# A change to a kernel

A Trainium2 kernel in raw Bass. Each change is traced through the code before it is run; then its result is given, and at the end why.

## The inputs

From the reference program:

~~~python
kernel_name = 'mk_conv_preact_d2_conv_nchw256_r2_909901'
_drawn_inputs = setup_inputs
def setup_inputs(seed: int=0):
    np.random.seed(seed)
    _w = jnp.asarray
    def _rec_inputs():
        import jax
        import jax.numpy as jnp
        _gk = jax.random.key(seed)
        x = -0.000125 + 0.9999 * jax.random.normal(jax.random.fold_in(_gk, 1), (2, 128, 128, 128), jnp.float32)
        return x
    x = _rec_inputs()
    def _L0_conv_setup():
        import jax, jax.numpy as jnp
        import numpy as np
        DIM = 128
        NUM_HEADS = 16
        WS = 8
        key = jax.random.key(seed)
        ks = jax.random.split(key, 6)
        B, C, H, W = (2, DIM, 128, 128)
        std = 1.0 / np.sqrt(C)
        x = jax.random.normal(ks[0], (B, C, H, W), dtype=jnp.float32)
        ac_w = jax.random.normal(ks[1], (C,), dtype=jnp.float32) * std
        ac_b = jax.random.normal(ks[2], (C,), dtype=jnp.float32) * 0.01
        qkv_w = jax.random.normal(ks[3], (3 * C, C), dtype=jnp.float32) * std
        proj_w = jax.random.normal(ks[4], (C, C), dtype=jnp.float32) * std
        proj_b = jax.random.normal(ks[5], (C,), dtype=jnp.float32) * 0.01
        return {'x': x, 'ac_w': ac_w, 'ac_b': ac_b, 'qkv_w': qkv_w, 'proj_w': proj_w, 'proj_b': proj_b}
    _L0_conv_all = _L0_conv_setup()
    _L0_conv_in = {k: v for k, v in _L0_conv_all.items() if k in ('ac_w', 'ac_b', 'qkv_w', 'proj_w', 'proj_b')}
    del _L0_conv_all
    def _L1_conv_setup():
        import jax, jax.numpy as jnp
        import numpy as np
        key = jax.random.key(seed)
        k1, k2, k3 = jax.random.split(key, 3)
        B, C, H, Wd = (16, 128, 56, 56)
        inp = jax.random.normal(k1, (B, C, H, Wd), dtype=jnp.float32)
        W = jax.random.normal(k2, (C, C, 3, 3), dtype=jnp.float32) / np.sqrt(C * 9)
        bias = jax.random.uniform(k3, (C, 1, 1), dtype=jnp.float32)
        return {'inp': inp, 'W': W, 'bias': bias}
    _L1_conv_all = _L1_conv_setup()
    _L1_conv_in = {k: v for k, v in _L1_conv_all.items() if k in ('W', 'bias')}
    del _L1_conv_all
    return {'x': x, 'L0_conv_ac_w': _L0_conv_in['ac_w'], 'L0_conv_ac_b': _L0_conv_in['ac_b'], 'L0_conv_qkv_w': _L0_conv_in['qkv_w'], 'L0_conv_proj_w': _L0_conv_in['proj_w'], 'L0_conv_proj_b': _L0_conv_in['proj_b'], 'L1_conv_W': _L1_conv_in['W'], 'L1_conv_bias': _L1_conv_in['bias']}
def setup_inputs(seed=0):
    import zlib
    import numpy as np
    out = dict(_drawn_inputs(seed))
    spreads = {}
    factors = {'L0_conv_ac_b': 40.345, 'L0_conv_proj_b': 5.661}
    for name, (base, spread) in spreads.items():
        noise = np.random.default_rng([zlib.crc32(name.encode()), seed]).standard_normal(out[name].shape)
        drawn = base * np.exp(spread * noise) if base else spread * noise
        out[name] = jnp.asarray(drawn.astype(out[name].dtype))
    for name, factor in factors.items():
        out[name] = (out[name] * factor).astype(out[name].dtype)
    return out
~~~

## The kernel

This version passes the check below. Parts that the changes do not touch are left out, as marked.

~~~python
from contextlib import ExitStack
import concourse.bass as bass
from concourse import mybir
F32 = mybir.dt.float32
F16 = mybir.dt.float16
ALU = mybir.AluOpType
ACT = mybir.ActivationFunctionType
AX = mybir.AxisListType
P = 128
BATCH = 2
C = 128
SIDE = 128
PIX = SIDE * SIDE
HEADS, HD, WS = 16, 8, 8
WIN = WS * WS
GROUPS, GC = 32, 4
EPS = 1e-5
UW = 8
UT = UW * WIN
UCOL = UW * WS
ACROSS = SIDE // UCOL
UNITS = PIX // UT
HR, HG, HJ = 2, 4, 2
# ... lines 24 to 26 left out
ROWS = HJ * HD * PARTS
HROWS = HD * PARTS
HP = HEADS // 2
VC = 4 * HD
HALF = 256
BUFS = 3
# ... lines 33 to 35 left out
PAIR_MAX = 4096.0
# ... lines 37 to 39 left out
CROWS = 8
CUNITS = SIDE // CROWS
XROWS = CROWS + 1
RING = 2 * CROWS + 2
OUTS = 2
WIDE = SIDE + 2
TAPS = 9
PLANES = 4
# ... lines 48 to 55 stand in the diff
    stackd = nc.dram_tensor("stack_scratch", [BUFS, 2, P, PARTS, UT], F16, kind="Internal").ap()
    ctx = ExitStack()
    with ctx:
        def sb(name, shape, dt=F32):
            return ctx.enter_context(nc.sbuf_tensor(name, shape, dt))
        img = sb("img", [P, SIDE, SIDE])
        k_pl = sb("k_pl", [P, BUFS, HG, UT], F16)
        q_bd = sb("q_bd", [P, BUFS, HR, HG, HJ, UT], F16)
        v_ext = sb("v_ext", [P, BUFS, UW, HP // HJ, HJ + 1, VC // 2])
# ... lines 65 to 69 left out
        pw = sb("pw", [P, P])
        c_hi = sb("c_hi", [P, MATS, P], F16)
        c_lo = sb("c_lo", [P, MATS, P], F16)
        adds = sb("adds", [P, HJ, VC])
        ident = sb("ident", [P, P])
        share = sb("share", [P, P])
        vecs = sb("vecs", [P, 4])
        st = sb("st", [P, UNITS, 6])
# ... lines 78 to 81 left out
        ws = sb("ws", [P, 9])
# ... lines 83 to 87 left out
        def part(at, n):
            return work[:, at:at + n]
        probs = [part(2048 * h, 2048).rearrange("p (s t) -> p s t", s=2) for h in range(2)]
        guess = [part(4096 + HALF * h, HALF) for h in range(2)]
        o_n = part(4608, 512)
        res = part(5120, 512)
        quot = [part(5632 + 2 * HALF * h, 2 * HALF) for h in range(2)]
        scaled = [quot[h][:, 0:HALF] for h in range(2)]
        near = [quot[h][:, HALF:2 * HALF] for h in range(2)]
        ahead = [part(6656 + e * 1024, 1024) for e in range(2)]
        cx = part(8960, XROWS * WIDE).rearrange("p (r c) -> p r c", r=XROWS)
        plane = [part(i * XROWS * (SIDE // 2), XROWS * (SIDE // 2)).rearrange("p (r c) -> p r c", r=XROWS) for i in range(PLANES)]
# ... lines 100 to 111 stand in the diff
        M_B = PV_B + 1
        NORM, SIDE_NORM, SIDE_SC = 0, ST_B, 12
        names = {}
        def sem(name, per=1):
            s = ctx.enter_context(nc.semaphore(name))
            names[name] = (s, per)
            return s
# ... lines 119 to 123 left out
        v_out = sem("v_out", 4)
        q_sent = sem("q_sent", 32); k_sent = sem("k_sent", 32)
        q_in = sem("q_in", 64); k_in = sem("k_in", 32)
        s_done = sem("s_done", 4); max_done = sem("max_done", 4)
        mt_done = sem("mt_done"); m_hi_done = sem("m_hi_done"); m_lo_done = sem("m_lo_done")
        m_in = sem("m_in", 64)
        st_done = sem("st_done", 4); exp_done = sem("exp_done", 4); pv_done = sem("pv_done", 4)
        ln_done = sem("ln_done", 2); guess_done = sem("guess_done", 2)
        quot_out = sem("quot_out", 2); less_done = sem("less_done", 2); o_done = sem("o_done", 2)
        proj_done = sem("proj_done"); res_done = sem("res_done"); x1_done = sem("x1_done")
        bn_done = sem("bn_done")
        cx_done = sem("cx_done"); planes_done = sem("planes_done", PLANES)
        x_hi_done = sem("x_hi_done", PLANES); x_lo_done = sem("x_lo_done", PLANES); carried = sem("carried")
        conv_done = sem("conv_done", PLANES); base_out = sem("base_out", 2); ends_out = sem("ends_out"); sums_out = sem("sums_out")
        cadd_done = sem("cadd_done", 2)
        out_done = [sem(f"out_done{e}", 16) for e in range(2)]; next_in = sem("next_in", 16); side_in = [sem(f"side_in{e}", 16) for e in range(2)]; side_done = sem("side_done", 2)
        w_in = sem("w_in"); x_in = [sem(f"x_in{i}") for i in range(LOADS)]
        pool_set = sem("pool_set"); pe_step = sem("pe_step"); act_step = sem("act_step")
# ... lines 142 to 151 stand in the diff
            eng.wait_ge(s, unit * per + (AHEAD * per + (per if k is None else k)))
        def pixels(u):
            return (u // ACROSS) * WS, (u % ACROSS) * UCOL
# ... lines 155 to 165 left out
        def iterations(b, one, late=None, at=0):
            for i in range(0 if b else -FIRST, UNITS + LAST):
                if i == at and late:
                    late()
                def live(lead):
                    d = i + lead
                    return 0 <= d < (UNITS if b or i >= UNITS else BATCH * UNITS)
                one(i, (i + b * UNITS) % BUFS, live)
# ... lines 174 to 178 left out
        def ring_rows(t):
            at = CROWS * (t % 2)
# ... lines 181 to 185 left out
        def outputs(buf, s):
            return buf.rearrange("p r (c e) -> p (r c) e", e=2)[:, :, s]
        def halves(buf):
            return buf.rearrange("p r (c e) -> p e (r c)", e=2)
        def v_heads(c, e):
            return ps[64 * e:64 * e + 64, GA, :].rearrange("p (a c k j d) -> p a c k j d", a=PAIRS, c=2, j=HJ, d=HD)[:, :, c, :, :, :]
        def v_columns(c, e, buf):
            return v_ext[64 * c:64 * c + 64, buf, e:UW:2, :, 0:HJ + 1:HJ, HD * c:HD * c + HD]
        A_SLOPE, A_OFF, A_MEAN, C_SLOPE, C_OFF, C_MINUS = 0, 1, 2, 3, 4, 5
# ... lines 195 to 211 stand in the diff
                    after(sp, lo, d)
                    to = stackd[md, which]
                    sp.dma_start(to[:, 0:2, :], qk[:, 2 * which:2 * which + 2, :]).then_inc(sent, 16)
                    sp.dma_start(to[:, 2, :], qk[:, 1 + which, :]).then_inc(sent, 16)
                def queries_in(d, md):
# ... lines 217 to 220 left out
                    for r in range(HR):
                        for j in range(HJ):
                            at = 64 * r + HROWS * j
# ... lines 224 to 231 left out
                def maxima(d, md):
                    after(sp, m_lo_done, d)
                    after(sp, st_done, d - BUFS)
                    for r in range(HR):
                        for k in range(2):
                            at = 64 * r + ROWS + k
                            sp.dma_start(q_bd[at:at + 1, md, r, :, :, :].rearrange("o g j (a t) -> o (g j a) t", a=PAIRS),
                                         m_pair[32 * r:32 * r + 32, k, :]).then_inc(m_in, 16)
                def one(i, m, live):
# ... lines 241 to 257 left out
                def side_load(k):
                    after(sp, side_done, k - 2)
                    row = side_strip(k) * CROWS
# ... lines 261 to 270 left out
                else:
                    onward(UNITS - 1, lambda lead: True)
                iterations(b, one, late=(lambda: refill(CUNITS - 1)) if b else None, at=2)
                def conv_one(t, top, bottom):
                    n = t + b * CUNITS
                    more = b + 1 < BATCH
                    after(sp, cadd_done, n)
                    after(sp, out_done[n % 2], n // 2 - 1)
                    sp.dma_start(out[b, :, t * CROWS:t * CROWS + CROWS, :], img[:, t * CROWS:t * CROWS + CROWS, :]).then_inc(out_done[n % 2], 16)
                    if more and t:
                        refill(t - 1)
                conv_units(conv_one)
            for e in range(2):
                after(sp, out_done[e], BATCH * CUNITS // 2 - 1)
        @block.gpsimd
        def _(pool):
# ... lines 287 to 299 left out
            g.affine_select(out=sv, in_=sv, compare_op=ALU.is_ge, fill=0.0,
                            base=0, pattern=[[-GC, GROUPS], [0, GC]], channel_multiplier=1).then_inc(pool_set, 1)
            pool.wait_ge(pool_set, 6)
            g.affine_select(out=sv, in_=sv, compare_op=ALU.is_ge, fill=0.0,
# ... lines 304 to 312 stand in the diff
            g.memset(adds[:, :, :], 0.0).then_inc(pool_set, 1)
            pool.wait_ge(pool_set, 11)
            for j in range(HJ):
                for c in range(2):
                    at = 2 * HD * j + HD * c
                    g.memset(adds[64 * c:64 * c + 64, j, at:at + HD], 1.0).then_inc(pool_set, 1)
                    pool.wait_ge(pool_set, 12 + 2 * j + c)
            for b in range(BATCH):
                def quotient(d, h):
                    after(pool, quot_out, d, h + 1)
                    after(pool, proj_done, d - 1)
                    g.tensor_scalar(near[h], near[h], -2.0, None, ALU.add).then_inc(less_done, 1)
                    after(pool, less_done, d, h + 1)
                    g.tensor_tensor(o_n[:, HALF * h:HALF * h + HALF], near[h], scaled[h], ALU.mult).then_inc(o_done, 1)
                def weak_part(d):
                    after(pool, g_hi_done, d)
# ... lines 329 to 339 stand in the diff
                        g.tensor_tensor(here, here, res.rearrange("p (r c) -> p r c", r=WS), ALU.add).then_inc(x1_done, 1)
                    if live(-1):
                        quotient(n - 1, 0)
                iterations(b, one)
                def residual(t, n):
                    c = c_out[n % OUTS].rearrange("p r (c e) -> p (r c) e", e=2)
                    x1 = img[:, t * CROWS:t * CROWS + CROWS, :].rearrange("p r (c e) -> p (r c) e", e=2)
                    after(pool, sums_out, n)
                    if t + 3 < CUNITS:
                        after(pool, planes_done, n + 3, 2)
                    g.tensor_tensor(x1[:, :, 0], c[:, :, 0], x1[:, :, 0], ALU.add).then_inc(cadd_done, 1)
                    if t + 3 < CUNITS:
                        after(pool, planes_done, n + 3, 4)
                    g.tensor_tensor(x1[:, :, 1], x1[:, :, 1], c[:, :, 1], ALU.subtract).then_inc(cadd_done, 1)
# ... lines 354 to 360 stand in the diff
            a = nc.scalar
            for n in COUNTED:
                s, per = names[n]
                act.sem_inc(s, AHEAD * per)
            act.preload_act_table_set("natural_log_exp_and_others")
            def root(k, column, bank):
                act.wait_ge(gvar_done, k + 1)
                a.activation(sc[:, column + 5:column + 6], ps[:, bank + 1, 0:1], ACT.Ln, bias=ws[:, R_EPS:R_EPS + 1]).then_inc(log_done, 1)
                act.wait_ge(log_done, k + 1)
                a.activation(sc[:, column + 6:column + 7], sc[:, column + 5:column + 6], ACT.Exp, scale=-0.5).then_inc(root_done, 1)
            act.wait_ge(pe_step, 3)
# ... lines 372 to 377 stand in the diff
                def exps(d, p):
# ... lines 379 to 381 left out
                    a.activation(probs[h][:, p % 2, :], ps[:, ST_B:ST_B + 2, :].rearrange("p w t -> p (w t)"), ACT.Exp,
                                 scale=ws[:, R_EXP:R_EXP + 1]).then_inc(exp_done, 1)
# ... lines 384 to 397 left out
                def strong_queries(d):
                    after(act, q_done, d)
                    after(act, q_sent, d - 1)
                    a.copy(qk[:, 1, :], ps[:, GA, :]).then_inc(q_hi_done, 1)
                def value_copies(d):
                    if d == 0:
                        act.wait_ge(pool_set, 10)
                    after(act, v_done, d)
# ... lines 406 to 422 stand in the diff
                                     ps[:, GB, :].rearrange("p (n y x) -> p n y x", y=WS, n=UW), ACT.Identity,
                                     scale=ws[:, R_RES:R_RES + 1], bias=vecs[:, 2:3]).then_inc(res_done, 1)
# ... lines 425 to 436 left out
                    if live(1):
                        after(act, mt_done, n + 1)
                        after(act, m_in, n)
                        a.mul(m_pair[:, 0, :], ps[0:PAIRS * HEADS, M_B, 0:P], 1.0 / PAIR_MAX).then_inc(m_hi_done, 1)
                    if live(3):
                        strong_queries(n + 3)
# ... lines 443 to 455 stand in the diff
                    def normed(t, n):
                        after(act, planes_done, n - 1)
                        last = XROWS - (1 if t == CUNITS - 1 else 0)
# ... lines 459 to 485 left out
        def _(dve):
            v = nc.vector
            chain = [0]
            def link(ins):
# ... lines 490 to 502 stand in the diff
            for col, src, f in ((S_QKV, ws[:, 6:7], QKV_SCALE), (S_CONV, ws[:, 7:8], CONV_SCALE),
                                (R_QKV, am[:, 6:7], 1.0 / QKV_SCALE), (R_CONV, am[:, 7:8], 1.0 / CONV_SCALE)):
                link(v.tensor_scalar(ws[:, col:col + 1], src, f, None, ALU.mult))
            link(v.tensor_scalar(ws[:, 5:6], ws[:, R_QKV:R_QKV + 1], HD ** -0.5, None, ALU.mult))
            link(v.tensor_tensor(ws[:, R_EXP:R_EXP + 1], ws[:, 5:6], ws[:, R_QKV:R_QKV + 1], ALU.mult))
            link(v.tensor_scalar(ws[:, R_RES:R_RES + 1], ws[:, R_QKV:R_QKV + 1], -1.0, None, ALU.mult))
            v.tensor_scalar(raw_qkv, raw_qkv, ws[:, S_QKV:S_QKV + 1], None, ALU.mult).then_inc(scaled_done, 1)
# ... lines 510 to 535 stand in the diff
            def spread(k, column, bank):
                mean, var, gm, dev, t0 = (sc[:, column + j:column + j + 1] for j in (0, 1, 2, 3, 7))
                dve.wait_ge(gmean_done, k + 1)
                link(v.tensor_tensor(t0, mean, ps[:, bank, 0:1], ALU.subtract))
                v.scalar_tensor_tensor(out=dev, in0=t0, scalar=t0, in1=var, op0=ALU.mult, op1=ALU.add).then_inc(dev_done, 1)
# ... lines 541 to 549 left out
            def affine(k, column, gv):
# ... lines 551 to 554 left out
                link(v.scalar_tensor_tensor(out=t1, in0=t0, scalar=gm, in1=vecs[:, 1:2], op0=ALU.mult, op1=ALU.subtract))
                v.tensor_tensor(cf[:, A_SLOPE:A_SLOPE + 1], t0, r, ALU.mult).then_inc(coef_ready, 1)
                v.tensor_scalar(cf[:, A_OFF:A_OFF + 1], t1, r, -1.0, ALU.mult, ALU.mult).then_inc(coef_ready, 1)
# ... lines 558 to 564 stand in the diff
                def image_part(d):
                    row, col = pixels(d % UNITS)
                    if UNITS <= d < SEAM_G:
                        return ahead[row // CROWS].rearrange("p (r c) -> p r c", r=CROWS)[:, :, col:col + UCOL]
# ... lines 569 to 588 left out
                def weak_keys(d):
                    after(dve, k_hi_done, d)
                    v.tensor_tensor(qk[:, 3, :], ps[:, GB, :], qk[:, 2, :], ALU.subtract).then_inc(k_lo_done, 1)
                def scale(d, h):
                    after(dve, guess_done, d, h + 1)
# ... lines 594 to 599 stand in the diff
                def row_max(d, p):
                    after(dve, s_done, d, p + 1)
                    if p == 0:
                        after(dve, mt_done, d - 1)
                    v.tensor_reduce(m_all[:, 0, :, p],
                                    ps[:, S_B:S_B + 2, :].rearrange("p r (a k) -> p (r a) k", k=WIN), AX.X,
# ... lines 606 to 619 stand in the diff
                        row_max(n + 1, 3)
                    if n == SIDE_T:
                        dve.wait_ge(log_done, 2)
# ... lines 623 to 626 left out
                    if live(1):
                        after(dve, m_hi_done, n + 1)
                        v.scalar_tensor_tensor(out=m_pair[:, 1, :], in0=ps[0:PAIRS * HEADS, M_B, 0:P], scalar=1.0 / PAIR_MAX,
                                               in1=m_pair[:, 0, :], op0=ALU.mult, op1=ALU.subtract).then_inc(m_lo_done, 1)
                    if live(3):
                        weak_queries(n + 3)
                        weak_keys(n + 3)
# ... lines 634 to 639 stand in the diff
                                   img[:, bass.ds(row, WS), bass.ds(col, UCOL)]).then_inc(bn_done, 1)
                    if live(5) and n + 5 != SEAM_G:
# ... lines 642 to 649 left out
                    if n == SIDE_T - 1:
                        after(dve, side_done, CUNITS - 1)
                        gather(SIDE_SC, side_st)
# ... lines 653 to 659 stand in the diff
                gm = spread(2 + b, 0, NORM)
                slope_of(2 + b, 0, ps[:, NORM + 1, 0:1], slope)
                v.tensor_scalar(cf[:, C_OFF:C_OFF + 1], gm, slope, -1.0, ALU.mult, ALU.mult).then_inc(coef_ready, 1)
# ... lines 663 to 666 left out
                dve.wait_ge(pads_zero, 4 * b + 3)
                def ends(n):
# ... lines 669 to 680 stand in the diff
                    ends(n)
                    middle_sums(n)
                def conv_one(t, top, bottom):
# ... lines 684 to 697 left out
                    def carry(n):
                        after(dve, conv_done, n - 1)
                        after(dve, x_lo_done, n)
                        flat = x_both.rearrange("p k i r c -> p (k i) (r c)")
                        w = SIDE // 2
                        v.tensor_copy(flat[:, :, 0:2 * w], flat[:, :, (RING - 2) * w:RING * w]).then_inc(carried, 1)
                    more = b + 1 < BATCH
# ... lines 705 to 725 left out
                    if not bottom:
                        low(2, t + 1, n + 1)
# ... lines 728 to 733 stand in the diff
                        clamped(SEAM_G)
                conv_units(conv_one)
        @block.tensor
        def _(pe):
            t_ = nc.tensor
# ... lines 739 to 742 left out
            t_.matmul(ps[:, 0, 0:2], ones[:, :], am[0:2, 4:6], start=True, stop=True).then_inc(pe_step, 1)
            pe.wait_ge(scaled_done, 1)
            for k in range(3):
                mm = t_.transpose(ps[:, 0, k * P:(k + 1) * P], raw_qkv[:, k, :], ident[:, :])
# ... lines 747 to 760 stand in the diff
            def norm_variance(k, column=0, bank=NORM):
                pe.wait_ge(dev_done, k + 1)
                t_.matmul(ps[:, bank + 1, 0:1], share[:, :], sc[:, column + 3:column + 4], start=True, stop=True).then_inc(gvar_done, 1)
# ... lines 764 to 777 left out
            for b in range(BATCH):
# ... lines 779 to 781 left out
                def v_rows(md):
                    r_hi, r_lo = (r[:, 2, :].rearrange("p (k c x) -> p c k x", c=2, x=HJ * HD) for r in (w_hi, w_lo))
                    for a in range(PAIRS):
                        tok = slice(a * P, a * P + P)
                        l_hi, l_lo = g_hi[:, md, tok], g_lo[:, md, tok]
                        for k, (lhs, rhs) in enumerate(((l_hi, r_hi), (l_lo, r_hi), (l_hi, r_lo))):
                            mm = t_.matmul(ps[:, GA, tok], lhs, rhs, start=(k == 0), stop=(k == 2))
                    mm.then_inc(v_done, 1)
                def scores(d, md, p):
# ... lines 791 to 796 left out
                    for g in range(HG):
                        for j in range(HJ):
                            for w in range(EACH):
                                tok = slice((EACH * p + w) * WIN, (EACH * p + w + 1) * WIN)
                                at = g * P + j * WIN
                                for r in range(HR):
                                    rows = slice(64 * r, 64 * r + ROWS)
                                    mm = t_.matmul(ps[64 * w:64 * w + 64, S_B + r, at:at + WIN],
# ... lines 805 to 807 left out
                def scores_t(d, md, p):
# ... lines 809 to 811 left out
                    for w in range(EACH):
                        tok = slice((EACH * p + w) * WIN, (EACH * p + w + 1) * WIN)
                        for g in range(HG):
                            a, c = g // 2, g % 2
                            mm = t_.matmul(ps[64 * c:64 * c + 64, ST_B + w, a * 256:a * 256 + 256],
# ... lines 817 to 845 left out
                def one(i, m, live):
# ... lines 847 to 913 left out
                    if live(-1):
                        if live(3):
# ... lines 916 to 926 stand in the diff
                late_spin(18)
                def conv_one(t, top, bottom):
# ... lines 929 to 934 stand in the diff
                        after(pe, (ends_out, base_out, sums_out, ends_out)[i], n - 2)
                        for k in range(ROW_TAPS):
                            q = i * ROW_TAPS + k
                            rows = slice(CROWS * (t % 2) + k, CROWS * (t % 2) + k + CROWS)
                            mm = three(ps[:, bank, :], c_hi[:, q, :], c_lo[:, q, :], x_hi[:, i, rows, :], x_lo[:, i, rows, :],
# ... lines 940 to 961 left out
~~~

## The check

Each version is built for the chip and then run in the instruction-level simulator with its race detector on. The run must end, and the outputs must be finite and agree with the reference within bounds. A version can fail by a data race, a semaphore race, a deadlock, NaN or inf, wrong values, a read of memory that it has not written, or a refusal by the build. The simulator fills memory that was never written with NaN and refuses most reads of bytes that still belong to an earlier tile.

## Change 1, to the kernel above

~~~diff
--- before.py
+++ after.py
@@ -48,8 +48,8 @@
 ROW_TAPS = 3
 MATS = PLANES * ROW_TAPS
 LOADS = 8
+EARLY = 2
 AHEAD = 8
-W_AT = -4
 SEAM_G = UNITS + 4
 SIDE_T = 26
 def build(nc, x, ac_w, ac_b, qkv_w, proj_w, proj_b, conv_w, conv_b, out):
@@ -100,12 +100,15 @@
         x_both = part(2304, PLANES * RING * (SIDE // 2)).bitcast(F16).rearrange("p (k i r c) -> p k i r c", k=2, i=PLANES, r=RING)
         x_hi, x_lo = x_both[:, 0, :, :, :], x_both[:, 1, :, :, :]
         c_out = [part(6912 + i * 1024, 1024).rearrange("p (r c) -> p r c", r=CROWS) for i in range(OUTS)]
+        c_last = v_ext[:, :, :, :, :, :].rearrange("p b n k s y -> p (b n k s y)")[:, 0:1024].rearrange("p (r c) -> p r c", r=CROWS)
+        def result(n):
+            return c_last if n == BATCH * CUNITS - 1 else c_out[n % OUTS]
         raw_qkv = part(0, 384).rearrange("p (t c) -> p t c", t=3)
         raw_proj = part(384, 128)
         raw_conv = part(2048, C * TAPS).rearrange("p (i k) -> p i k", k=TAPS)
         mixed = part(3200, 2 * ROW_TAPS * C).rearrange("p (m k i) -> p m k i", m=2, k=ROW_TAPS)
-        outer = part(5632, ROW_TAPS * C).rearrange("p (k i) -> p k i", k=ROW_TAPS)
-        middle = part(6016, ROW_TAPS * C).rearrange("p (k i) -> p k i", k=ROW_TAPS)
+        halved = part(4608, C * TAPS).rearrange("p (i k) -> p i k", k=TAPS)
+        outer = part(5760, ROW_TAPS * C).rearrange("p (k i) -> p k i", k=ROW_TAPS)
         ones = work[0:2, 512:512 + P]
         ps = ctx.enter_context(nc.psum_tensor("ps", [P, 8, 512], F32))
         S_B, ST_B, PV_B, GA, GB = 0, 2, 4, 6, 7
@@ -142,10 +145,10 @@
         dve_step = sem("dve_step"); coef_ready = sem("coef_ready"); pads_zero = sem("pads_zero")
         aggr_done = sem("aggr_done"); gmean_done = sem("gmean_done"); dev_done = sem("dev_done")
         gvar_done = sem("gvar_done"); log_done = sem("log_done"); root_done = sem("root_done"); side_read = sem("side_read")
-        amax_done = sem("amax_done"); diag_done = sem("diag_done"); scaled_done = sem("scaled_done"); mixed_done = sem("mixed_done"); weights_done = sem("weights_done")
+        amax_done = sem("amax_done"); diag_done = sem("diag_done"); scaled_done = sem("scaled_done"); halved_done = sem("halved_done"); outer_done = sem("outer_done"); mixed_done = sem("mixed_done"); weights_done = sem("weights_done")
         COUNTED = [n for n in names if n not in (
             "w_in pool_set pe_step act_step dve_step coef_ready pads_zero "
-            "amax_done diag_done scaled_done aggr_done gmean_done dev_done gvar_done log_done root_done side_read weights_done mixed_done".split()) and not n.startswith("x_in")]
+            "amax_done diag_done scaled_done halved_done outer_done aggr_done gmean_done dev_done gvar_done log_done root_done side_read weights_done mixed_done".split()) and not n.startswith("x_in")]
         def after(eng, s, unit, k=None):
             name = next(n for n, (h, _) in names.items() if h is s)
             per = names[name][1]
@@ -195,17 +198,21 @@
         S_QKV, S_CONV, R_QKV, R_CONV, R_EXP, R_RES, R_MINUS, R_EPS = 0, 1, 2, 3, 4, 5, 6, 8
         @block.sync
         def _(sp):
+            rows = SIDE // LOADS
+            def image_load(i):
+                sp.dma_start(img[:, rows * i:rows * i + rows, :], x[0, :, rows * i:rows * i + rows, :]).then_inc(x_in[i], 16)
+            for i in range(EARLY):
+                image_load(i)
             sp.dma_start(raw_qkv, qkv_w.rearrange("(t d) c -> d t c", t=3)).then_inc(w_in, 16)
+            sp.dma_start(raw_conv, conv_w.rearrange("o i h w -> o i (h w)")).then_inc(w_in, 16)
             for c in range(2):
                 sp.dma_start(raw_proj.rearrange("o (a j c d) -> o a j c d", j=HJ, c=2, d=HD)[:, :, :, c, :],
                              proj_w.rearrange("o (a c j d) -> o a c j d", c=2, j=HJ, d=HD)[:, :, c, :, :]).then_inc(w_in, 16)
-            sp.dma_start(raw_conv, conv_w.rearrange("o i h w -> o i (h w)")).then_inc(w_in, 16)
             for i, v in enumerate((ac_w, ac_b, proj_b)):
                 sp.dma_start(vecs[:, i:i + 1], v.rearrange("(c a) -> c a", a=1)).then_inc(w_in, 16)
             sp.dma_start(vecs[:, 3:4], conv_b.rearrange("c a b -> c (a b)")).then_inc(w_in, 16)
-            rows = SIDE // LOADS
-            for i in range(LOADS):
-                sp.dma_start(img[:, rows * i:rows * i + rows, :], x[0, :, rows * i:rows * i + rows, :]).then_inc(x_in[i], 16)
+            for i in range(EARLY, LOADS):
+                image_load(i)
             sp.wait_ge(pool_set, 9)
             for b in range(BATCH):
                 def write(which, d, md, lo, sent):
@@ -304,9 +311,15 @@
                             base=GC - 1, pattern=[[GC, GROUPS], [0, GC]], channel_multiplier=-1).then_inc(pool_set, 1)
             pool.wait_ge(pool_set, 7)
             pool.wait_ge(scaled_done, 1)
+            g.memset(k_pl[:, :, :, :], -PAIR_MAX).then_inc(pool_set, 1)
+            pool.wait_ge(pool_set, 8)
+            taps = [halved[:, :, k:TAPS:3].rearrange("p i k -> p k i") for k in range(3)]
+            pool.wait_ge(halved_done, 2)
+            g.tensor_tensor(outer, taps[0], taps[2], ALU.add).then_inc(outer_done, 1)
+            pool.wait_ge(outer_done, 1)
+            for e, op in enumerate((ALU.add, ALU.subtract)):
+                g.tensor_tensor(mixed[:, e, :, :], outer, taps[1], op).then_inc(mixed_done, 1)
             g.memset(q_bd[:, :, :, :, :, :].bitcast(F32), 0.0).then_inc(pool_set, 1)
-            pool.wait_ge(pool_set, 8)
-            g.memset(k_pl[:, :, :, :], -PAIR_MAX).then_inc(pool_set, 1)
             pool.wait_ge(pool_set, 9)
             g.memset(v_ext[:, :, :, :, :, :], 0.0).then_inc(pool_set, 1)
             pool.wait_ge(pool_set, 10)
@@ -329,11 +342,11 @@
                     g.tensor_tensor(g_lo[:, slot(d), :], gated[:, 1, :], g_hi[:, slot(d), :], ALU.subtract).then_inc(g_lo_done, 1)
                 def one(i, m, live):
                     n = i + b * UNITS
-                    if live(-2):
+                    if live(-2) and i - 2 != UNITS - 1:
                         quotient(n - 2, 1)
                     if live(3) and n + 3 != SEAM_G - 1:
                         weak_part(n + 3)
-                    if live(-3):
+                    if live(-3) and i - 3 != UNITS - 1:
                         row, col = pixels(i - 3)
                         here = img[:, bass.ds(row, WS), bass.ds(col, UCOL)]
                         after(pool, res_done, n - 3)
@@ -354,7 +367,8 @@
                 def conv_one(t, top, bottom):
                     if top and b + 1 < BATCH:
                         weak_part(SEAM_G - 1)
-                    residual(t, t + b * CUNITS)
+                    if b + 1 < BATCH or not bottom:
+                        residual(t, t + b * CUNITS)
                 conv_units(conv_one)
         @block.scalar
         def _(act):
@@ -372,6 +386,13 @@
             a.copy(w_hi[:, :, :], ps[:, 0, 0:3 * P].rearrange("p (t d) -> p t d", t=3)).then_inc(act_step, 1)
             act.wait_ge(pe_step, 4)
             a.copy(pw[:, :], ps[:, 1, 0:P]).then_inc(act_step, 1)
+            act.wait_ge(scaled_done, 1)
+            a.activation(raw_conv, raw_conv, ACT.Identity, scale=ws[:, S_CONV:S_CONV + 1]).then_inc(halved_done, 1)
+            act.wait_ge(halved_done, 1)
+            a.mul(halved, raw_conv, 0.5).then_inc(halved_done, 1)
+            for j in range(MATS // 4):
+                act.wait_ge(pe_step, 5 + j)
+                a.copy(c_hi[:, 4 * j:4 * j + 4, :], ps[:, 2 + j, :].rearrange("p (t d) -> p t d", d=P)).then_inc(act_step, 1)
             for b in range(BATCH):
                 if b == 0:
                     root(0, 0, NORM)
@@ -406,17 +427,18 @@
                     after(act, pv_done, d - BUFS)
                     for c, e in ((0, 0), (0, 1), (1, 0), (1, 1)):
                         a.copy(v_columns(c, e, slot(d)), v_heads(c, e)).then_inc(v_out, 1)
-                def strong_weights():
-                    for j in range(MATS // 4):
-                        act.wait_ge(pe_step, 5 + j)
-                        a.copy(c_hi[:, 4 * j:4 * j + 4, :], ps[:, 2 + j, :].rearrange("p (t d) -> p t d", d=P)).then_inc(act_step, 1)
                 def one(i, m, live):
                     n = i + b * UNITS
                     if live(-1):
                         exps(n - 1, 3)
                     if live(4):
                         strong_part(n + 4)
-                    if live(-2):
+                    if live(-2) and i - 2 == UNITS - 1:
+                        row, col = pixels(UNITS - 1)
+                        here = img[:, row:row + WS, col:col + UCOL]
+                        after(act, gpre_done, n - 2)
+                        a.activation(here, here, ACT.Identity, bias=vecs[:, 2:3]).then_inc(res_done, 1)
+                    elif live(-2):
                         after(act, proj_done, n - 2)
                         after(act, x1_done, n - 3)
                         a.activation(res.rearrange("p (y n x) -> p n y x", y=WS, n=UW),
@@ -443,13 +465,14 @@
                     if live(0):
                         exps(n, 2)
                         guesses(n, 0)
-                iterations(b, one, late=None if b else strong_weights, at=W_AT + 2)
+                iterations(b, one)
                 root(2 + b, 0, NORM)
                 def bases(n):
                     after(act, conv_done, n, 2)
-                    after(act, cadd_done, n - OUTS)
+                    if n < BATCH * CUNITS - 1:
+                        after(act, cadd_done, n - OUTS)
                     for e, (col, bias) in enumerate(((R_CONV, vecs[:, 3:4]), (R_MINUS, cf[:, C_MINUS:C_MINUS + 1]))):
-                        a.activation(outputs(c_out[n % OUTS], e), ps[:, PLANES * (n % 2) + 1, :], ACT.Identity,
+                        a.activation(outputs(result(n), e), ps[:, PLANES * (n % 2) + 1, :], ACT.Identity,
                                      scale=ws[:, col:col + 1], bias=bias).then_inc(base_out, 1)
                 def conv_one(t, top, bottom):
                     n = t + b * CUNITS
@@ -490,13 +513,21 @@
                 chain[0] += 1
                 ins.then_inc(dve_step, 1)
                 dve.wait_ge(dve_step, chain[0])
+            flat = img[:, :, :].rearrange("p r c -> p (r c)")
+            def first_statistics(i):
+                dve.wait_ge(x_in[i * LOADS // UNITS], 16)
+                return v.bn_stats(st[:, i, :], flat[:, i * UT:(i + 1) * UT])
+            for i in range(EARLY * UNITS // LOADS):
+                first_statistics(i)
             dve.wait_ge(w_in, 16 * 8)
             v.tensor_reduce(am[:, 0:1], raw_qkv, AX.XY, ALU.max, apply_absolute_value=True).then_inc(amax_done, 1)
             v.tensor_reduce(am[:, 1:2], raw_conv, AX.XY, ALU.max, apply_absolute_value=True).then_inc(amax_done, 1)
+            first_statistics(EARLY * UNITS // LOADS)
             dve.wait_ge(pe_step, 1)
             link(v.tensor_reduce(am[0:2, 2:3], ps[0:2, 0, 0:P], AX.X, ALU.max))
             dve.wait_ge(pool_set, 5)
             v.tensor_scalar(am[0:2, 4:6], ident[0:2, 0:2], am[0:2, 2:3], None, ALU.mult).then_inc(diag_done, 1)
+            first_statistics(EARLY * UNITS // LOADS + 1)
             dve.wait_ge(pe_step, 2)
             link(v.tensor_scalar(am[:, 6:8], ps[:, 0, 0:2], TINY, None, ALU.max))
             link(v.reciprocal(ws[:, 6:8], am[:, 6:8]))
@@ -510,26 +541,15 @@
             v.memset(ws[:, R_EPS:R_EPS + 1], EPS)
             v.tensor_scalar(cf[:, C_MINUS:C_MINUS + 1], vecs[:, 3:4], -1.0, None, ALU.mult)
             link(v.tensor_scalar(ws[:, R_MINUS:R_MINUS + 1], ws[:, R_CONV:R_CONV + 1], -1.0, None, ALU.mult))
-            def weights():
-                taps = [raw_conv[:, :, k:TAPS:3].rearrange("p i k -> p k i") for k in range(3)]
-                link(v.tensor_scalar(raw_conv, raw_conv, ws[:, S_CONV:S_CONV + 1], None, ALU.mult))
-                v.tensor_scalar(middle, taps[1], 0.5, None, ALU.mult)
-                link(v.tensor_tensor(outer, taps[0], taps[2], ALU.add))
-                for e, op in enumerate((ALU.add, ALU.subtract)):
-                    v.scalar_tensor_tensor(out=mixed[:, e, :, :], in0=outer, scalar=0.5, in1=middle, op0=ALU.mult,
-                                           op1=op).then_inc(mixed_done, 1)
-            def weak_weights():
-                for j in range(MATS // 4):
-                    dve.wait_ge(act_step, 3 + j)
-                    v.tensor_tensor(c_lo[:, 4 * j:4 * j + 4, :], ps[:, 2 + j, :].rearrange("p (t d) -> p t d", d=P),
-                                    c_hi[:, 4 * j:4 * j + 4, :], ALU.subtract).then_inc(weights_done, 1)
-            flat = img[:, :, :].rearrange("p r c -> p (r c)")
-            for i in range(UNITS):
-                if i == 2:
+            def weak_weights(j):
+                dve.wait_ge(act_step, 3 + j)
+                v.tensor_tensor(c_lo[:, 4 * j:4 * j + 4, :], ps[:, 2 + j, :].rearrange("p (t d) -> p t d", d=P),
+                                c_hi[:, 4 * j:4 * j + 4, :], ALU.subtract).then_inc(weights_done, 1)
+            for i in range(EARLY * UNITS // LOADS + 2, UNITS):
+                if i == EARLY * UNITS // LOADS + 4:
                     dve.wait_ge(act_step, 1)
                     link(v.tensor_tensor(w_lo[:, :, :], ps[:, 0, 0:3 * P].rearrange("p (t d) -> p t d", d=P), w_hi[:, :, :], ALU.subtract))
-                dve.wait_ge(x_in[i * LOADS // UNITS], 16)
-                stats = v.bn_stats(st[:, i, :], flat[:, i * UT:(i + 1) * UT])
+                stats = first_statistics(i)
             link(stats)
             def gather(column, stats):
                 v.bn_aggr(sc[:, column:column + 2], stats[:, :, :].rearrange("p u s -> p (u s)")).then_inc(aggr_done, 1)
@@ -558,7 +578,10 @@
             for b in range(BATCH):
                 if b == 0:
                     gather(0, st)
+                    weak_weights(0)
                     spread(0, 0, NORM)
+                    weak_weights(1)
+                    weak_weights(2)
                     affine(0, 0, ps[:, NORM + 1, 0:1])
                     dve.wait_ge(coef_ready, 3)
                 pixel_order = gated[:, 0, :].rearrange("p (y c) -> p y c", y=WS)
@@ -594,6 +617,19 @@
                     after(dve, o_done, d - 1, h + 1)
                     v.tensor_tensor(quot[h].rearrange("p (s t) -> p s t", s=2), ps[:, PV_B + h, :].rearrange("p (s t) -> p s t", s=2),
                                     guess[h].unsqueeze(1).broadcast_to([P, 2, HALF]), ALU.mult).then_inc(quot_out, 1)
+                def last_quotient(d):
+                    after(dve, proj_done, d - 1)
+                    after(dve, quot_out, d)
+                    v.tensor_scalar(near[1], near[1], -2.0, None, ALU.add).then_inc(less_done, 1)
+                    after(dve, less_done, d)
+                    v.tensor_tensor(o_n[:, HALF:2 * HALF], near[1], scaled[1], ALU.mult).then_inc(o_done, 1)
+                def last_residual(d):
+                    row, col = pixels(UNITS - 1)
+                    here = img[:, row:row + WS, col:col + UCOL]
+                    after(dve, res_done, d)
+                    after(dve, proj_done, d)
+                    v.scalar_tensor_tensor(out=here, in0=ps[:, GB, :].rearrange("p (y c) -> p y c", y=WS),
+                                           scalar=ws[:, R_RES:R_RES + 1], in1=here, op0=ALU.mult, op1=ALU.add).then_inc(x1_done, 1)
                 def side_half(k):
                     after(dve, side_in[(k // 2) % 2], k // 4)
                     v.bn_stats(side_st[:, k, :], ahead[(k // 2) % 2][:, 512 * (k % 2):512 * (k % 2) + 512]).then_inc(side_done, 1)
@@ -606,14 +642,14 @@
                                     ALU.max).then_inc(max_done, 1)
                 def one(i, m, live):
                     n = i + b * UNITS
-                    if b == 0 and i == W_AT + 3:
-                        weak_weights()
                     if live(5) and n + 5 != SEAM_G:
                         sloped(n + 5)
                     if live(1):
                         row_max(n + 1, 2)
                     if live(-1):
                         scale(n - 1, 1)
+                        if i - 1 == UNITS - 1:
+                            last_quotient(n - 1)
                     if n == SIDE_T:
                         spread(1, SIDE_SC, SIDE_NORM)
                     if live(1):
@@ -634,6 +670,8 @@
                     if live(2):
                         row_max(n + 2, 0)
                     if live(-3):
+                        if i - 3 == UNITS - 1:
+                            last_residual(n - 3)
                         row, col = pixels(i - 3)
                         after(dve, x1_done, n - 3)
                         v.bn_stats(st[:, i - 3, :],
@@ -653,7 +691,7 @@
                     if n == SIDE_T:
                         affine(1, SIDE_SC, sc[:, SIDE_SC + 4:SIDE_SC + 5])
                         dve.wait_ge(coef_ready, 6)
-                iterations(b, one, late=None if b else weights, at=W_AT)
+                iterations(b, one)
                 after(dve, bn_done, (b + 1) * UNITS - 1)
                 slope = cf[:, C_SLOPE:C_SLOPE + 1]
                 gather(0, st)
@@ -669,12 +707,12 @@
                     bank = PLANES * (n % 2)
                     after(dve, base_out, n)
                     after(dve, conv_done, n)
-                    c = halves(c_out[n % OUTS])
+                    c = halves(result(n))
                     v.scalar_tensor_tensor(out=c, in0=ps[:, bank:bank + PLANES:PLANES - 1, :], scalar=ws[:, R_CONV:R_CONV + 1], in1=c,
                                            op0=ALU.mult, op1=ALU.add).then_inc(ends_out, 1)
                 def middle_sums(n):
                     after(dve, ends_out, n)
-                    c = halves(c_out[n % OUTS])
+                    c = halves(result(n))
                     v.scalar_tensor_tensor(out=c, in0=ps[:, PLANES * (n % 2) + 2, :].unsqueeze(1).broadcast_to([P, 2, 512]),
                                            scalar=ws[:, R_CONV:R_CONV + 1], in1=c, op0=ALU.mult, op1=ALU.add).then_inc(sums_out, 1)
                 def sums(n):
@@ -728,6 +766,12 @@
                         low(3, t + 1, n + 1)
                     if bottom:
                         sums(n)
+                        if not more:
+                            after(dve, sums_out, n)
+                            c = result(n).rearrange("p r (c e) -> p r c e", e=2)
+                            x1 = img[:, t * CROWS:t * CROWS + CROWS, :].rearrange("p r (c e) -> p r c e", e=2)
+                            for e, op in enumerate((ALU.add, ALU.subtract)):
+                                v.tensor_tensor(x1[:, :, :, e], x1[:, :, :, e], c[:, :, :, e], op).then_inc(cadd_done, 1)
                     if more and t == 8:
                         sloped(SEAM_G)
                         multiplied(SEAM_G)
@@ -747,14 +791,13 @@
             mm.then_inc(pe_step, 1)
             mm = t_.transpose(ps[:, 1, 0:P], raw_proj, ident[:, :])
             mm.then_inc(pe_step, 1)
-            def turned_weights():
-                pe.wait_ge(mixed_done, 2)
-                for q in range(MATS):
-                    i, k = divmod(q, ROW_TAPS)
-                    src = mixed[:, i - 1, k, :] if i in (1, 2) else raw_conv[:, :, 3 * k + (0 if i == 0 else 2)]
-                    mm = t_.transpose(ps[:, 2 + q // 4, (q % 4) * P:(q % 4 + 1) * P], src, ident[:, :])
-                    if q % 4 == 3:
-                        mm.then_inc(pe_step, 1)
+            pe.wait_ge(mixed_done, 2)
+            for q in range(MATS):
+                i, k = divmod(q, ROW_TAPS)
+                src = mixed[:, i - 1, k, :] if i in (1, 2) else raw_conv[:, :, 3 * k + (0 if i == 0 else 2)]
+                mm = t_.transpose(ps[:, 2 + q // 4, (q % 4) * P:(q % 4 + 1) * P], src, ident[:, :])
+                if q % 4 == 3:
+                    mm.then_inc(pe_step, 1)
             def norm_mean(k, column=0, bank=NORM):
                 pe.wait_ge(aggr_done, k + 1)
                 t_.matmul(ps[:, bank, 0:1], share[:, :], sc[:, column:column + 1], start=True, stop=True).then_inc(gmean_done, 1)
@@ -916,11 +959,18 @@
                             after(pe, k_lo_done, n + 3)
                         else:
                             after(pe, res_done, n - 2)
-                        after(pe, o_done, n - 1)
-                        t_.matmul(ps[:, GB, :], pw[:, :], o_n, start=True, stop=True).then_inc(proj_done, 1)
+                        if i == UNITS:
+                            for h in range(2):
+                                after(pe, o_done, n - 1, h + 1)
+                                to = ps[:, GB, :].rearrange("p (y n x) -> p n y x", y=WS, n=UW)[:, UW // 2 * h:UW // 2 * h + UW // 2]
+                                mm = t_.matmul(to, pw[:, :], o_n[:, HALF * h:HALF * h + HALF], start=True, stop=True)
+                            mm.then_inc(proj_done, 1)
+                        else:
+                            after(pe, o_done, n - 1)
+                            t_.matmul(ps[:, GB, :], pw[:, :], o_n, start=True, stop=True).then_inc(proj_done, 1)
                     if live(2):
                         scores(n + 2, (m + 2) % BUFS, 1)
-                iterations(b, one, late=None if b else turned_weights, at=W_AT + 2)
+                iterations(b, one)
                 late_spin(16)
                 norm_mean(2 + b)
                 norm_variance(2 + b)
@@ -929,6 +979,19 @@
                     n = t + b * CUNITS
                     for i in range(PLANES):
                         bank = PLANES * (n % 2) + i
+                        if top:
+                            after(pe, x_hi_done, n, i + 1)
+                            after(pe, (ends_out, base_out, sums_out, ends_out)[i], n - 2)
+                            for k in range(2 * ROW_TAPS):
+                                c = (c_hi, c_lo)[k // ROW_TAPS]
+                                t_.matmul(ps[:, bank, :], c[:, i * ROW_TAPS + k % ROW_TAPS, :],
+                                          x_hi[:, i, k % ROW_TAPS:k % ROW_TAPS + CROWS, :], start=(k == 0), stop=False)
+                            after(pe, x_lo_done, n, i + 1)
+                            for k in range(ROW_TAPS):
+                                mm = t_.matmul(ps[:, bank, :], c_hi[:, i * ROW_TAPS + k, :], x_lo[:, i, k:k + CROWS, :],
+                                               start=False, stop=(k == ROW_TAPS - 1))
+                            mm.then_inc(conv_done, 1)
+                            continue
                         after(pe, x_lo_done, n, i + 1)
                         if i == 0 and t and t % 2 == 0:
                             after(pe, carried, carries(b, t - 1))
~~~

### Trace

1. The diff in order.
- Constants: `EARLY = 2` is added and `W_AT` goes.
- Buffers: `c_last` is 1024 columns of `v_ext`; `halved` is at work 4608 to 5760, `outer` at 5760 to 6144; `middle` goes.
- Semaphores `halved_done` and `outer_done` are added, outside COUNTED.
- SP: two image loads go first, and `raw_conv` moves up.
- Pool: memset order changes; `outer` and `mixed` are computed here; unit 31's second quotient, its residual add and the last conv residual leave Pool.
- ACT: scales `raw_conv`, writes `halved`, copies `c_hi` early; unit 31 adds the bias to `img`; `bases` uses `result(n)`.
- DVE: early statistics, `weak_weights(j)`, `last_quotient`, `last_residual`, and the last conv adds.
- PE: the weight transposes move into the prologue, the unit 31 projection is split in two, and the top conv unit is reordered.

2. Weight loads. `dve.wait_ge(w_in, 16 * 8)` needs eight DMAs: qkv 1, conv 1, proj 2, three vectors, conv_b 1. That makes 8. The image loads keep one semaphore each.

3. Early statistics. UNITS is 16384/512 = 32, and EARLY*UNITS//LOADS = 8. Units 0 to 7 go first, then 8, 9, then the loop 10 to 31. Each is written once; unit 8 waits on `x_in[2]`, unit 31 on `x_in[7]`. `link(stats)` closes the last one. The `w_lo` subtraction now comes at i = 12, after `act_step` 1, and still precedes `gather`, so bank 0 is read before `norm_mean` can write it.

4. Could the prologue deadlock? ACT passes `pe_step` 3 and 4, then `scaled_done`, then raises `halved_done` to 2. Pool passes `halved_done` 2, `outer_done` 1 and raises `mixed_done` to 2. PE then transposes 12 matrices, raising `pe_step` to 5, 6, 7. ACT copies raise `act_step` to 3, 4, 5, and DVE waits for `3 + j`. Nothing earlier in that chain waits on a DVE instruction after the `scaled_done` increment. No cycle.

5. Values and aliases of the weights. `halved` is half of the scaled `raw_conv`; `outer` is tap 0 plus tap 2 of it; `mixed` is `outer` plus or minus tap 1. This equals the old 0.5*outer ± middle. `halved` ends at 5760, where `outer` begins. The scaling of `raw_conv` follows the absolute-max read: `diag_done` follows `pe_step` 1 on DVE, and `scaled_done` comes later on the same queue. Pool touches only SBUF here. Banks 2 to 4 are read by ACT, then by DVE after `act_step`. Where PE waits on `weights_done` lies in omitted lines.

6. Pool memsets. `k_pl` raises `pool_set` to 8, `q_bd` to 9, `v_ext` to 10. SP waits for 9, so both `k_pl` and `q_bd` are filled; ACT waits for 10 before the value copies. Counts agree.

7. `last_quotient`, at i = 32 with d = 31 in the first batch. Thresholds by `after` are unit*per + AHEAD*per + k, with per = 2 and AHEAD = 8.
- Pool still runs `quotient(n - 1, 0)` at i = 32: it waits `quot_out` (31, 1) and `proj_done` 30, then `near[0]` gets its add with `less_done` +1, then `after(pool, less_done, d, h + 1)`, threshold 62 + 16 + 1 = 79.
- DVE runs `last_quotient(31)`: it waits `proj_done` 30 and `quot_out` 31 in full, then adds -2 to `near[1]` with `less_done` +1, then waits for 62 + 16 + 2 = 80.

Question: can the DVE increment meet Pool's wait for 79? `proj_done` 30 implies that both `o_done` of unit 30 have come, so the count stands at 78. From there the two increments come from two engines. Before the change both came from Pool in order: `quotient(n - 1, 0)` at i = 32, then `quotient(n - 2, 1)` at i = 33. Now DVE's precondition is `scale(31, 1)`, whose waits are `guess_done` (31, 2) and `o_done` (30, 2). Neither involves Pool's unit 31 work. So the DVE increment can make 79 while Pool's own `near[0]` add is unfinished, and Pool's multiply by `scaled[0]` would go ahead on an incomplete `near[0]`. The wait can be met by either increment: a semaphore race.

8. Does the same happen to `o_done`? PE at i == UNITS waits `after(pe, o_done, n - 1, h + 1)` with h = 0: threshold 79 again. Pool raises it for `o_n[:, 0:256]`, DVE for `o_n[:, 256:512]`. DVE first waits for `less_done` 80, which orders Pool's subtraction but not Pool's following multiply. DVE's `o_done` can therefore arrive before Pool's, and PE would then multiply the first half of `o_n` before it is written. This is a second wait of the same kind.

9. `x1_done`. DVE's `last_residual(31)` at i = 34 comes after its own `after(dve, x1_done, n - 3)` for unit 30 at i = 33, so Pool's earlier increments are all in. The next wait is for 31 itself, on DVE. This one stays ordered. The read of GB waits `proj_done` 31, and `here` was biased under `res_done` 31.

10. `cadd_done` at the end. SP waits for unit 30 with threshold 60 + 16 + 2 = 78. Pool raises it in `residual(14, 30)` after `sums_out` 30. DVE raises it for unit 31 after `sums_out` 31. `bases(31)` no longer waits on `cadd_done`, since `if n < BATCH * CUNITS - 1` skips it, and no printed line makes DVE wait for Pool's unit 30. DVE's two increments can meet SP's wait while Pool is still writing the rows that SP sends. Omitted DVE lines could add a wait here.

11. Remaining places. `c_last` needs 1024 of 3*8*4*3*16 = 4608 columns; `v_ext` was last read by PE value products that precede the convolution on PE's queue, and `base_out` follows `conv_done` 31. The split projection writes columns of both halves of bank GB with `start=True` each. The Trainium skill's PSUM page says a `first_mm` clears bits and not data, and nothing accumulates afterwards, so both halves survive. The top conv group opens with `start=(k == 0)`, closes with `stop` on its ninth matmul, and keeps the sum of three products.

12. Weighing. The prologue moves close. The faults lie in semaphores that used to count one engine's ordered increments and now count two engines' unordered ones: `less_done` and `o_done` in unit 31 of each batch, then `cadd_done` at the end. The `less_done` wait is met first, and the lack of order exists on every schedule. The forecast is a semaphore race, with wrong data only on schedules where DVE wins.

Verdict before the run: it fails with a semaphore race (chance of passing: 10 in 100).

### Result

The version failed with a semaphore race.

~~~text
SemaphoreRace: DVE (I-7619) increments semaphore 129:less_done from 79 to 80 and is not ordered after Pool (I-2395)'s wait for it >= 79, which can be met by Pool (I-2393) (incremented it to 79) and also by this update: on hardware the wait may pass after either.
~~~

## Trying a fix

Steps 7, 8 and 10 found this. The update from 79 to 80 is the `near[1]` subtraction in `last_quotient(31)`; the wait for 79 and I-2393 are Pool's `quotient(31, 0)`. Ordering DVE behind Pool's first `o_done` of unit 31 settles both semaphores; `cadd_done` needs its own wait.

~~~diff
--- before.py
+++ after.py
@@ -621,4 +621,5 @@
                     after(dve, proj_done, d - 1)
                     after(dve, quot_out, d)
+                    after(dve, o_done, d, 1)
                     v.tensor_scalar(near[1], near[1], -2.0, None, ALU.add).then_inc(less_done, 1)
                     after(dve, less_done, d)
@@ -769,4 +770,5 @@
                         if not more:
                             after(dve, sums_out, n)
+                            after(dve, cadd_done, n - 1)
                             c = result(n).rearrange("p r (c e) -> p r c e", e=2)
                             x1 = img[:, t * CROWS:t * CROWS + CROWS, :].rearrange("p r (c e) -> p r c e", e=2)
~~~

Pool raises `o_done` to 79 after its wait for `less_done` 79, so both DVE increments in `last_quotient` come after what the waits counted. Pool's first half of unit 31 needs only `quot_out` and `proj_done` 30, hence no cycle in the printed lines. Waiting for `cadd_done` of unit 30 likewise needs only `sums_out` 30, which DVE has raised already. The remaining risk is a hidden fault in the rewritten prologue, `c_last`, or left-out waits. Chance of passing: 82 in 100.

The patched version passed the check.

The run confirms that the patched version passes; the `cadd_done` wait was not tested alone, and nothing was run on a chip. The patch cures the fault but orders more than needed: DVE's second half of unit 31 now waits for Pool's first, and the last adds for unit 30's. "needs only `quot_out` and `proj_done` 30" is false: at i = 32 Pool also waits earlier in its queue on `after(pool, res_done, n - 3)`, for unit 29. "needs only `sums_out` 30" is too strong in the same way: earlier in Pool's queue `residual(12, 28)` waits on `planes_done` of unit 31.

## Why change 1 failed

The rule is that of a wait for at least a count: an increment that the wait does not count, and that could meet it in place of a counted one, must be ordered after the wait, or after the increments that the wait counts. Before the change Pool's own queue gave that order, since it made every `less_done` and `o_done` increment after ACT's opening `sem_inc`.

Not run: whether an early pass harms the chip here. Pool's add and multiply on `near[0]` cover the same partitions, and the Trainium skill's GPSIMD page places the stale read where a different core wrote the partitions. Whether this pair can go wrong on a chip was not tested. The sibling `o_done` race could let PE read `o_n` before Pool writes it, a real hazard.

The trace in hindsight. The forecast of a semaphore race was right, and step 7 decided it; it is the only step that the message settles. Steps 8 and 10 are not named by it, but the printed waits support them, and the patched version adds order for both. Step 9's claim for `x1_done` fits, since the patched version leaves it alone. Step 11's claim that the value products on PE precede the convolution rests on left-out lines. Step 10 admitted that omitted DVE lines might add a wait.

To carry over. When part of one engine's work moves to another engine, recheck every semaphore it incremented: a wait for at least a count, such as the one with `h + 1`, is safe only if each increment that it does not count, and that could meet it in place of a counted one, is ordered after that wait, or after the increments that the wait counts.
